# A change to a kernel

A Trainium2 kernel in Tile. Each change is traced through the code before it is run; then its result is given, and at the end why.

## The inputs

From the reference program:

~~~python
kernel_name = 'mk_seq_preln_d4_jaxref_r8_2dfd1f'
~~~

The reference program's inputs, by name, type and shape:

~~~text
L0_attn_x: float32 [4, 1024, 128]
L0_attn_Wq: float32 [128, 128]
L0_attn_Wk: float32 [128, 128]
L0_attn_Wv: float32 [128, 128]
L0_attn_Wb: float32 [128, 8]
L0_attn_ln_w: float32 [128]
L0_attn_ln_b: float32 [128]
L0_ffn_W1: float32 [128, 512]
L0_ffn_b1: float32 [512]
L0_ffn_quantum_phases: float32 [512]
L0_ffn_quantum_weights_real: float32 [512]
L0_ffn_quantum_weights_imag: float32 [512]
L0_ffn_W2: float32 [512, 128]
L0_ffn_b2: float32 [128]
L1_attn_W_Q: float32 [128, 128]
L1_attn_W_KV: float32 [128, 256]
L1_attn_W1: float32 [128, 128]
L1_attn_b1: float32 [128]
L1_attn_W2: float32 [128, 128]
L1_attn_b2: float32 [128]
L1_ffn_gate_w: float32 [128, 8]
L1_ffn_gate_b: float32 [8]
L1_ffn_expert_w: float32 [8, 128, 128]
L1_ffn_expert_b: float32 [8, 128]
L2_attn_Wq: float32 [128, 128]
L2_attn_bq: float32 [128]
L2_attn_Wk: float32 [128, 128]
L2_attn_bk: float32 [128]
L2_attn_Wv: float32 [128, 1024]
L2_attn_bv: float32 [1024]
L2_attn_gamma: float32 [128]
L2_attn_beta: float32 [128]
L2_ffn_W_r: float32 [128, 128]
L2_ffn_W_k: float32 [128, 128]
L2_ffn_W_v: float32 [128, 128]
L2_ffn_mu_r: float32 [128]
L2_ffn_mu_k: float32 [128]
L3_attn_q_w: float32 [128, 128]
L3_attn_k_w: float32 [128, 128]
L3_attn_v_w: float32 [128, 128]
L3_attn_out_w: float32 [128, 128]
L3_attn_out_b: float32 [128]
L3_ffn_w_gate: float32 [8, 128]
L3_ffn_w1: float32 [8, 128, 64]
L3_ffn_w2: float32 [8, 64, 128]
L3_ffn_w3: float32 [8, 128, 64]
L3_ffn_sw1: float32 [128, 128]
L3_ffn_sw2: float32 [128, 128]
L3_ffn_sw3: float32 [128, 128]
L3_ffn_expert_bias: float32 [8]
~~~

## The kernel

This version passes the check below. Parts that the changes do not touch are left out, as marked.

~~~python
import math
from contextlib import ExitStack
import concourse.bass as bass
import concourse.tile as tile
from concourse import mybir
from concourse._compat import with_exitstack
from concourse.masks import make_identity
F32 = mybir.dt.float32
AF = mybir.ActivationFunctionType
ALU = mybir.AluOpType
AX = mybir.AxisListType
PSUM = bass.MemoryType.PSUM
P = 128
NB, SEQ, D = 4, 1024, 128
TPB = SEQ // P
# ... lines 16 to 20 left out
class Net:
# ... lines 22 to 57 left out
    def tok(self, t, n=P):
# ... lines 59 to 72 left out
    def layernorm(self, twice=None):
        tc = self.tc
        with tc.tile_pool(name="ln", bufs=2) as pool, tc.tile_pool(name="ln_ps", bufs=4, space=PSUM) as ps:
# ... lines 76 to 81 left out
    def ln_moments(self, pool, b, twice=None):
# ... lines 83 to 85 left out
        s, q = self.ahead.pop(b)
# ... lines 87 to 101 left out
    def ln_roots(self, pool, bs):
# ... lines 103 to 106 left out
        for b in bs:
            del self.ahead[b]
        rs, nm = (pool.tile([P, len(bs), TPB], F32, tag=f"{t}{len(bs)}", name=t) for t in ("rs", "nm"))
        own = slice(bs[0], bs[-1] + 1)
        nc.scalar.activation(rs, self.sums[:, 1, own, :], AF.Sqrt, bias=self.eps, scale=1.0 / D)
        nc.vector.reciprocal(rs, rs)
        nc.vector.scalar_tensor_tensor(nm, self.sums[:, 0, own, :], -0.5, rs, ALU.mult, ALU.mult)
# ... lines 114 to 141 left out
    def ln_scale(self, pool, ps, b, by, twice=None):
# ... lines 143 to 145 left out
        for n in range(TPB // 4):
# ... lines 147 to 149 left out
            dst = self.tok(b * TPB + 4 * n, 512)
# ... lines 151 to 163 left out
    def l0_attn_load(self):
        nc = self.nc
        w = self.const.tile([P, 264], F32, tag="wkvb", name="wkvb")
# ... lines 167 to 170 left out
    def l0_attn(self):
        nc, tc = self.nc, self.tc
        wkvb, wq, ln_w, ln_b = self.l0
        H, HD, C = 8, 16, 32
        NS, LAG = SEQ // C, 15
        PARTS = (1, 4, 8, 12, 16, 20, 24, 28, 31)
        mm = nc.tensor.matmul
        tok = self.xnT.rearrange("p (c r) -> p c r", r=P)
        with ExitStack() as c_:
# ... lines 180 to 182 left out
            ld = dram.tile([NS, NB, H, C, C], F32, tag="ld", name="ld")
            td = dram.tile([NS, NB, H, C, C], F32, tag="td", name="td")
# ... lines 185 to 197 left out
            vk = one.tile([P, NS, H, 2 * HD], F32, tag="vk", name="vk")
            beta = one.tile([P, NS, H], F32, tag="beta", name="beta")
            rn = one.tile([P, NS, H], F32, tag="rn", name="rn")
            kns = ring(LAG + 2, [P, H, C], "kn")
# ... lines 202 to 205 left out
            pick = one.tile([P, 4, HD], F32, tag="pick", name="pick")
            bb = one.tile([P, NB], F32, tag="bb", name="bb")
            nbb = one.tile([P, NB], F32, tag="nbb", name="nbb")
            upper = one.tile([P, P], F32, tag="upper", name="upper")
            above = one.tile([P, C, C], F32, tag="above", name="above")
            clear(ups + kns)
            nc.gpsimd.memset(above, -1.0)
            nc.gpsimd.affine_select(
                out=above, in_=above, compare_op=ALU.is_gt, fill=0.0, base=0,
                pattern=[[-1, C], [1, C]], channel_multiplier=0,
            )
            def masks():
                nc.gpsimd.memset(bb, 1.0)
                band(bb, NB, 0, C, 0)
                nc.gpsimd.tensor_scalar_mul(nbb, bb, -1.0)
                nc.gpsimd.memset(upper, 1.0)
                band(upper.rearrange("p (b i) -> p b i", b=NB), NB, 0, C, C)
                nc.gpsimd.affine_select(
                    out=upper, in_=upper, compare_op=ALU.is_ge, fill=0.0, base=0,
                    pattern=[[1, P]], channel_multiplier=-1,
                )
            quarter = self.ident.rearrange("p (j v) -> p j v", j=4)
            nc.gpsimd.tensor_copy(pick, quarter[:, :, 0:HD])
            clear(Ss)
            for S in Ss:
                nc.gpsimd.tensor_scalar_mul(
# ... lines 232 to 238 stand in the diff
            def heads(a):
                return a.rearrange("p (h d) -> p h d", h=H)
            def spread(a):
                return a.unsqueeze(2).to_broadcast([P, H, HD])
            psc = c_.enter_context(tc.tile_pool(name="dns", bufs=1, space=PSUM))
            ptp = c_.enter_context(tc.tile_pool(name="dnt", bufs=1, space=PSUM))
            psp = c_.enter_context(tc.tile_pool(name="dnu", bufs=1, space=PSUM))
            psm = c_.enter_context(tc.tile_pool(name="dnm", bufs=2, space=PSUM))
            sp = psp.tile([P, 2, NB, 64], F32, tag="sp", name="sp")
            z = ups[0].rearrange("p a b -> p (a b)")
            def no_state():
                for g in range(2):
                    mm(
                        sp[:, g].rearrange("p a b -> p (a b)"), lhsT=z[:, 0:P], rhs=z, start=g == 0, stop=True,
                        skip_group_check=True,
                    )
            kT, qs, Ls, Ts, late = {}, {}, {}, {}, {}
            wide = psc.tile([P, 4, 512], F32, tag="sc", name="wide")
            srs, snm, s_, q_ = (two.tile([P, NB, TPB], F32, tag=f"n{i}", name=f"n{i}", bufs=1) for i in range(4))
            def combine(lo, hi):
                own = slice(lo, hi)
                self.ln_combine(two, self.st0[:, :, own, :], s_[:, :, own], q_[:, :, own])
                rs = srs[:, :, own]
# ... lines 262 to 268 stand in the diff
                xns[i] = xn = two.tile([P, NB, D], F32, tag="xn", name="xn")
                for b in range(NB):
                    rows = self.x[:, b * TPB + i, :]
                    sl, bl = srs[:, b, i : i + 1], snm[:, b, i : i + 1]
                    if i < 2:
                        nc.scalar.activation(xn[:, b, :], rows, AF.Identity, bias=bl, scale=sl)
                    else:
                        nc.gpsimd.tensor_scalar(xn[:, b, :], rows, sl, bl, ALU.mult, ALU.add)
            def turn(i):
                xn = xns.pop(i)
                for b in range(NB):
                    nc.tensor.transpose(xp[:, b, :], xn[:, b, :], self.ident)
                nc.scalar.copy(
                    tok[:, 4 * i : 4 * i + 4].rearrange("p c (b t) -> p b c t", b=NB),
# ... lines 283 to 316 stand in the diff
                own = rn[:, lo:hi, :]
                nc.scalar.activation(own, own, AF.Sqrt)
                nc.vector.tensor_scalar_max(own, own, 1e-12)
                nc.vector.reciprocal(own, own)
            def score(w, r, use):
                sc = wide[:, :, 2 * P * use : 2 * P * use + 2 * P]
                for g in range(2):
                    for j in range(4):
                        hr = slice(32 * j, 32 * j + 32)
                        mm(sc[:, j, g * P : g * P + P], lhsT=w[hr, g, :], rhs=r[hr, g, :], start=True, stop=True)
                return sc.rearrange("p j (g t) -> p j g t", g=2)
            def flip(c):
                kn = kns[c % len(kns)]
                nc.gpsimd.tensor_mul(kn[:, :, 0:HD], vk[:, c, :, 0:HD], spread(rn[:, c, :]))
                nc.gpsimd.tensor_mul(vk[:, c, :, 0:HD], kn[:, :, 0:HD], spread(beta[:, c, :]))
                tp = ptp.tile([P, 2, 2, P], F32, tag="tp", name="tp")
                for i, t in enumerate((kn, vk[:, c])):
                    for g in range(2):
                        nc.tensor.transpose(
                            tp[:, i, g, :], t[:, 4 * g : 4 * g + 4, :].rearrange("p a b -> p (a b)"), self.ident
                        )
                yield
                kt = two.tile([P, 2, P], F32, tag="kt", name="kt", bufs=LAG + 1)
                nc.scalar.copy(kt, tp[:, 0])
                bt = two.tile([P, 2, P], F32, tag="bt", name="bt", bufs=3)
                nc.scalar.copy(bt, tp[:, 1])
                kT[c] = (kt, bt)
            def gram(c):
                kt, bt = kT[c]
                sc = score(kt, bt, 0)
                yield
                kk = two.tile([P, H, P], F32, tag="kk", name="kk")
                nc.scalar.copy(kk.rearrange("p (j g) t -> p j g t", g=2), sc)
                for b in range(NB):
                    r = slice(C * b, C * b + C)
                    nc.sync.dma_start(ld[c, b].rearrange("h s t -> s h t"), kk[r, :, r])
                if c % 4 == 3:
                    Ls[c // 4] = L = two.tile([P, C, C], F32, tag="L", name="L", bufs=3)
                    nc.sync.dma_start(L, ld[c - 3 : c + 1].rearrange("c b h s t -> (c b h) s t"))
            def solve(n, part):
# ... lines 357 to 359 left out
                T, L = Ts[n], Ls[n]
# ... lines 361 to 370 left out
                if part == 7:
                    nc.vector.memset(T.rearrange("p a b -> p (a b)")[:, 0 : C * C : C + 1], 1.0)
                    nc.sync.dma_start(td[4 * n : 4 * n + 4].rearrange("c b h s t -> (c b h) s t"), T)
                    del Ls[n]
            def by_turns(runs):
                while runs:
                    runs = [r for r in runs if next(r, self) is not self]
                    yield
            def fetch(c):
                tb = tbs[c % len(tbs)]
                for b in range(NB):
                    r = slice(C * b, C * b + C)
                    nc.sync.dma_start(tb[r, :, r], td[c, b].rearrange("h s t -> s h t"))
            def query(n, g):
                if g == 0:
                    qs[n] = two.tile([P, 4, 2, P], F32, tag="qp", name="qp")
                pq = ptp.tile([P, 2, 2, P], F32, tag="tp", name="pq").rearrange("p a b c -> p (a b c)")
                mm(
                    pq, lhsT=wqp[:, 4 * g : 4 * g + 4, :].rearrange("p a b -> p (a b)"),
                    rhs=tok[:, 4 * n : 4 * n + 4], start=True, stop=True,
                )
                nc.scalar.copy(qs[n][:, :, g, :], pq.rearrange("p (c t) -> p c t", c=4))
            def apply(c):
                tb = tbs[c % len(tbs)]
                wp = psm.tile([P, 2, P], F32, tag="sm", name="wp")
                for g in range(2):
                    for j in range(4):
                        mm(
                            wp[32 * j : 32 * j + 32, g, :], lhsT=vk[:, c, 4 * g + j, :], rhs=tb[:, 2 * j + g, :],
# ... lines 400 to 402 left out
            def with_state(out, w, g, start=True):
                for b in range(NB):
                    r = slice(C * b, C * b + C)
                    mm(out[r, g, :], lhsT=w[:, g, r], rhs=Ss[c % 2][:, g, b, :], start=start, stop=True, skip_group_check=not start)
            def attend(c):
                sc = score(kT[c][0], qs[c // 4][:, c % 4], 1)
                mt = two.tile([P, H, P], F32, tag="mt", name="mt")
                nc.vector.tensor_mul(
                    mt.rearrange("p (j g) t -> p j g t", g=2), sc,
                    upper.unsqueeze(1).unsqueeze(2).to_broadcast([P, 4, 2, P]),
                )
                del kT[c]
                return mt
# ... lines 416 to 434 left out
            def norm(n):
                o, mv, rs = outs.pop(n)
# ... lines 437 to 445 left out
            def every(k):
                n = (slot - k) // 4
                return (n,) if (slot - k) % 4 == 0 and 0 <= n < NS // 4 else ()
            parts = {}
            for n in range(NS // 4):
                for i in range(8):
                    when = 4 * n - 10 + i
                    if n == 0:
                        when = -10 + i // 2
                    elif n == 1:
                        when = -6 + i
                    parts.setdefault(when, {}).setdefault(n, []).append(i)
            def several(n, own):
                for i in own:
                    yield from solve(n, i)
            for b in range(NB):
                for i in range(TPB):
                    nc.vector.bn_stats(self.st0[:, b, i, :], self.x[:, b * TPB + i, :])
                    if (b, i) == (NB - 1, 0):
                        combine(0, 1)
                        normalize(0)
                        turn(0)
                        project(0)
            combine(1, TPB)
            take_keys(0)
# ... lines 471 to 478 stand in the diff
                    next(first[c][k], None)
# ... lines 480 to 495 stand in the diff
            values(0)
            go(2, 1)
            normalize(2)
# ... lines 499 to 515 stand in the diff
                if 0 <= c + 2 < NS:
                    fetch(c + 2)
                for _ in cut:
                    pass
                if run:
                    mt = late.pop(c)
                    up = psm.tile([P, 2, 64], F32, tag="sm", name="up")
                    for g in range(2):
                        with_state(up, wus.pop(c) if g else wus[c], g)
                if 0 <= c + LAG + 1 < NS:
                    ahead.append(flip(c + LAG + 1))
                if 4 <= c + LAG < NS:
# ... lines 528 to 539 stand in the diff
                    ux = two.tile([P, 2, NB, 64], F32, tag="ux", name="ux")
                    for b in range(NB):
                        nc.scalar.mul(ux[:, :, b, :], up, nbb[:, b : b + 1])
                for step in ahead[0:1]:
                    next(step, None)
                if run:
                    u = ups[c % 2]
# ... lines 547 to 564 stand in the diff
                    for g in range(2):
                        mm(
                            sp[:, g].rearrange("p a b -> p (a b)"),
                            lhsT=kns[c % len(kns)][:, 4 * g : 4 * g + 4, :].rearrange("p a b -> p (a b)"),
                            rhs=ux[:, g].rearrange("p a b -> p (a b)"), start=False, stop=True, skip_group_check=True,
                        )
                    if c + 1 < NS:
                        for j in range(4):
                            r, d = slice(32 * j, 32 * j + HD), slice(HD * j, HD * j + HD)
                            nc.scalar.copy(Ss[(c + 1) % 2][r, :, :, d], sp[r, :, :, d])
                new = apply(c + 1) if 0 <= c + 1 < NS else None
                if run:
                    oT = psm.tile([P, 2, P], F32, tag="sm", name="oT")
                    for g in range(2):
                        for j in range(4):
                            mm(
                                oT[32 * j : 32 * j + 32, g, :], lhsT=u[:, 4 * g + j, :], rhs=mt[:, 2 * j + g, :],
                                start=True, stop=True,
                            )
                    ot = two.tile([P, 2, P], F32, tag="ot", name="ot")
                    nc.scalar.copy(ot, oT)
                if new is not None:
                    wus[c + 1] = wu = two.tile([P, 2, P], F32, tag="wu", name="wu")
                    nc.scalar.copy(wu, new)
                if 0 <= c + 2 < NS:
                    late[c + 2] = attend(c + 2)
                for g in range(2):
                    for i in every(g - 4):
                        query(i, g)
                if run:
                    op = psm.tile([P, 2, 64], F32, tag="sm", name="op")
                    for g in range(2):
                        with_state(op, qs[c // 4][:, c % 4], g, g == 0)
                    for g in range(2):
                        mm(
# ... lines 600 to 605 left out
                if 0 <= slot < TPB:
                    nc.gpsimd.tensor_add(of(slot), of(slot), ln_b.unsqueeze(1).to_broadcast([P, NB, D]))
                if slot in reloads:
                    reload(reloads.index(slot))
                if slot - 1 in reloads:
                    moments(reloads.index(slot - 1))
                if slot - 2 in reloads:
                    norm(reloads.index(slot - 2))
                if slot - 3 in reloads:
                    next_moments(reloads.index(slot - 3))
    def l0_ffn_load(self):
        W2 = self.w["L0_ffn_W2"]
        self.f0 = dict(
# ... lines 619 to 629 left out
    def l0_ffn(self, behind):
# ... lines 631 to 634 left out
        with ExitStack() as c_:
            ln = c_.enter_context(tc.tile_pool(name="f0l", bufs=2))
            few = c_.enter_context(tc.tile_pool(name="f0m", bufs=4))
            lps = c_.enter_context(tc.tile_pool(name="f0q", bufs=2, space=PSUM))
# ... lines 639 to 657 left out
            def chunk(n):
                act = two.tile([P, NF, 512], F32, tag="act", name="act")
                for c in range(NF):
                    hp = ph.tile([P, 512], F32, tag="hp", name="hp")
                    nc.tensor.matmul(
                        hp, lhsT=f["W1"][:, c * P : (c + 1) * P], rhs=self.tok(4 * n, 512), start=True, stop=True
# ... lines 664 to 711 left out
    def l1_attn(self):
# ... lines 713 to 716 left out
        with ExitStack() as c_:
# ... lines 718 to 722 left out
            def project(bs, few, ln, lps, ps):
                by = self.ln_roots(few, bs)
                if bs[0] == 0:
                    self.l1_mask(ln, mask)
                for b, m in zip(bs, by):
                    self.ln_scale(ln, lps, b, m)
                    for s in range(0, SEQ, 512):
                        for dst, cols in ((kT, slice(0, 128)), (vT, slice(128, 256))):
                            pp = ps.tile([P, 512], F32, tag="pp" if ps.name == "f0k" else "hp", name="pp")
                            nc.tensor.matmul(
                                pp, lhsT=wkv[:, cols], rhs=self.tok(b * TPB + s // P, 512), start=True, stop=True
                            )
                            at = dst[:, s // CH : (s + 512) // CH, b, :]
                            px = pp.rearrange("p (c t) -> p c t", t=CH)
                            if dst is kT:
                                nc.vector.tensor_copy(at, px)
                            else:
                                nc.scalar.copy(at, px)
            self.l0_ffn(project)
# ... lines 742 to 745 left out
        with tc.tile_pool(name="l1o", bufs=2) as two, tc.tile_pool(name="l1q", bufs=2, space=PSUM) as ps:
# ... lines 747 to 754 left out
            b2p = ps.tile([1, D], F32, tag="two", name="b2p", bufs=1)
# ... lines 756 to 758 left out
            bp = ps.tile([P, D], F32, tag="two", name="bp", bufs=1)
            nc.tensor.matmul(bp, lhsT=self.ones[0:1, :], rhs=b2r, start=True, stop=True)
            b2 = two.tile([P, D], F32, tag="b2", name="b2", bufs=1)
            nc.vector.tensor_copy(b2, bp)
            for n in range(NB * SEQ // 512):
                hp = ps.tile([P, 512], F32, tag="hp", name="hp")
                nc.tensor.matmul(hp, lhsT=qw, rhs=self.tok(4 * n, 512), start=True, stop=True)
# ... lines 766 to 783 left out
    def l1_rounds(self, keep, kT, vT, mask):
# ... lines 785 to 791 left out
        mm = nc.tensor.matmul
        bad = keep.tile([1, 1], mybir.dt.int32, tag="bad", name="bad")
        with ExitStack() as c_:
# ... lines 795 to 812 left out
            class Chunk:
# ... lines 814 to 821 left out
                def gram(self):
                    self.gp = sq(pgr, "gr")
                    mm(self.gp, lhsT=self.k, rhs=self.k, start=True, stop=True)
# ... lines 825 to 832 left out
                def h_corr(self, first):
                    if first:
                        self.hp = sq(php, "hp")
                    mm(self.hp, lhsT=self.dh, rhs=self.gam, start=first, stop=not first)
                def h_main(self, start, stop):
                    if start:
                        self.hp = sq(php, "hp")
                    mm(self.hp, lhsT=W1, rhs=self.k, start=start, stop=stop)
# ... lines 841 to 845 left out
                def dy_gram(self):
                    ep = sq(pgr, "gr")
                    mm(ep, lhsT=self.dy, rhs=self.dy, start=True, stop=True)
                    self.dlt = sq(two, "dlt")
                    nc.vector.tensor_mul(self.dlt, ep, mask)
                def y_corr(self):
                    self.yp = sq(pyp, "yp")
                    mm(self.yp, lhsT=self.dr, rhs=self.lam, start=True, stop=False)
                def y_main(self, start=False):
                    if start:
                        self.yp = sq(pgr, "gr")
                    mm(self.yp, lhsT=W2, rhs=self.a, start=start, stop=True)
# ... lines 858 to 873 left out
                def a_gram(self):
                    self.lp = sq(pgr, "gr")
                    mm(self.lp, lhsT=self.a, rhs=self.a, start=True, stop=True)
# ... lines 877 to 879 left out
                def dp_corr(self):
                    self.dp = sq(pyp, "dp")
                    mm(self.dp, lhsT=self.dlt, rhs=self.last_ar[:, 0:P], start=True, stop=False)
                def dp_main(self, start=False):
                    if start:
                        self.dp = sq(pgr, "gr")
                    mm(self.dp, lhsT=self.dy, rhs=W2T, start=start, stop=True)
# ... lines 887 to 905 left out
            q.gram()
# ... lines 907 to 921 left out
            for c in range(NC):
# ... lines 923 to 962 left out
                ahead("gram")
                ahead("gamma")
                u1 = sq(pyp, "dp")
                mm(u1, lhsT=q.kr, rhs=q.dh, start=True, stop=True)
# ... lines 967 to 971 left out
                mm(u2, lhsT=q.ar[:, 0:P], rhs=q.dr, start=True, stop=True)
                ahead("h_main", True, False)
                ub = ptr.tile([P, 2], F32, tag="tr", name="ub")
                mm(ub, lhsT=q.dh, rhs=both, start=True, stop=True)
# ... lines 976 to 981 left out
                mm(u3, lhsT=q.dr, rhs=q.ar, start=True, stop=True)
# ... lines 983 to 987 left out
            mm(tp, lhsT=self.ones[:, 0:1], rhs=most.rearrange("p c i q -> p (c i q)"), start=True, stop=True)
# ... lines 989 to 1002 left out
    def l1_steps(self, kT, vT):
# ... lines 1004 to 1007 left out
        with tc.tile_pool(name="stc", bufs=1) as one, tc.tile_pool(name="st", bufs=2) as two, tc.tile_pool(
# ... lines 1009 to 1020 left out
    def l1_step(self, ps, sb, k, v):
# ... lines 1022 to 1032 left out
        nc.scalar.activation(s, hp, AF.Sigmoid, bias=B1)
# ... lines 1034 to 1045 left out
        for i, t in enumerate((a, g, dy, k)):
# ... lines 1047 to 1071 left out
    def gates(self, pool, psum, w, bias, t0=0, n=NT):
        nc, E = self.nc, 8
        gp = psum.tile([P, n, E], F32, tag="gp", name="gp", bufs=1)
        for t in range(n):
            nc.tensor.matmul(gp[:, t, :], lhsT=self.tok(t0 + t), rhs=w, start=True, stop=True)
# ... lines 1077 to 1090 left out
    def l1_ffn(self):
# ... lines 1092 to 1094 left out
        with ExitStack() as c:
            ln = c.enter_context(tc.tile_pool(name="f1l", bufs=2))
            lps = c.enter_context(tc.tile_pool(name="f1q", bufs=2, space=PSUM))
# ... lines 1098 to 1103 left out
            ps = c.enter_context(tc.tile_pool(name="f1p", bufs=2, space=PSUM))
            def weights(b):
# ... lines 1106 to 1109 left out
                sm = one.tile([P, TPB], F32, tag="sm", name="sm")
                nc.vector.tensor_reduce(sm, g, axis=AX.X, op=ALU.add)
                z = one.tile([P, TPB], F32, tag="z", name="z")
                nc.vector.tensor_scalar(z, sm, 0.0, None, ALU.is_equal)
                nc.vector.tensor_add(sm, sm, z)
                nc.vector.reciprocal(sm, sm)
                nc.vector.tensor_mul(g, g, sm.unsqueeze(2).to_broadcast([P, TPB, E]))
                return g
            def biases(b, g):
# ... lines 1119 to 1122 left out
                for n in range(TPB // 4):
                    bp = ps.tile([P, 4, D], F32, tag="bp", name="bp", bufs=1)
                    nc.tensor.matmul(
                        bp.rearrange("p a b -> p (a b)"), lhsT=gT,
                        rhs=eb[:, 4 * n : 4 * n + 4, :].rearrange("p a b -> p (a b)"), start=True, stop=True,
                    )
                    self.add_four(b * TPB + 4 * n, bp)
            def tile_of(t, g):
                xs = self.x[:, t, :]
                eps = []
                for h in range(2):
                    ep = ps.tile([P, 4, D], F32, tag="ep", name="ep", bufs=3)
                    nc.tensor.matmul(
                        ep.rearrange("p a b -> p (a b)"), lhsT=self.tok(t),
# ... lines 1137 to 1157 left out
    def padded(self, pool, tag, src, H, HD):
# ... lines 1159 to 1161 left out
        nc.gpsimd.tensor_copy(t[:, :, 0:HD], src.rearrange("p (h d) -> p h d", h=H))
        return t
    def attentions(self):
# ... lines 1165 to 1168 left out
        LAG = 11
# ... lines 1170 to 1172 left out
        class Layer:
            def __init__(self, H, HD, scale, first, ws):
                self.H, self.HD, self.scale, self.first = H, HD, scale, first
# ... lines 1176 to 1178 left out
        with ExitStack() as c:
# ... lines 1180 to 1183 left out
            sm = c.enter_context(tc.tile_pool(name="ats", bufs=4, space=PSUM))
# ... lines 1185 to 1188 left out
            vp = sm.tile([P, P], F32, tag="sm", name="vp")
            nc.tensor.matmul(vp, lhsT=self.ones[0:1, :], rhs=row, start=True, stop=True)
            vrow = one.tile([P, P], F32, tag="vrow", name="vrow")
            nc.vector.tensor_copy(vrow, vp)
# ... lines 1193 to 1196 left out
            ends = M * TURNS + LAG + 1
# ... lines 1198 to 1201 left out
            cp = sm.tile([P, 1], F32, tag="sm", name="cp")
# ... lines 1203 to 1228 left out
            state = [dict(q=qring[m % 3], k=kring[m % 3]) for m in range(M)]
            batch = [dict() for _ in range(2 * NB)]
            for m, st in enumerate(state):
                L = st["L"] = two_ if m < three.first else three
# ... lines 1233 to 1237 left out
            def pair(name):
                return [pap.tile([P, 512], F32, tag="pa", name=name) for _ in range(2)]
# ... lines 1240 to 1251 left out
            def value(n):
                ba = batch[n]
                L, b = ba["L"], ba["b"]
                pv = products("pv", lambda i: self.tok(b * TPB + i), L.wv)
                cut = TPB // 2 * L.H
                v = [vring[n % 2][:, i * cut : i * cut + cut, 0 : L.HD] for i in range(2)]
                pv = [p.rearrange("p (i d) -> p i d", d=L.HD) for p in pv]
# ... lines 1259 to 1262 left out
                row = vrow.rearrange("p (h d) -> p h d", h=L.H).unsqueeze(1).to_broadcast([P, 4, L.H, L.HD])
# ... lines 1264 to 1270 left out
            def project(n, name):
                ba = batch[n]
                L, b = ba["L"], ba["b"]
                w_, col_ = (L.wk, L.kcol) if name == "k" else (L.wq, L.qcol)
                ba[name] = t = wide(name)
                pp = pair("pp")
                for i in range(2):
                    nc.tensor.matmul(pp[i], lhsT=w_, rhs=self.tok(b * TPB + 4 * i, 512), start=True, stop=True)
                lo, hi = halves(t)
                if col_ is None:
                    nc.scalar.copy(lo, pp[0])
                    nc.vector.tensor_copy(hi, pp[1])
                else:
                    nc.scalar.activation(lo, pp[0], AF.Identity, bias=col_)
                    if n < 2:
                        nc.scalar.activation(hi, pp[1], AF.Identity, bias=col_)
                    else:
                        nc.vector.tensor_scalar_add(hi, pp[1], col_)
            def spread(m, name):
                st = state[m]
                t, src, L = st[name], st["ba"][name], st["L"]
                for j in range(4):
                    h = 4 * st["g"] + j
                    nc.sync.dma_start(t[32 * j : 32 * j + L.HD, :], src[h * L.HD : (h + 1) * L.HD, :])
                if name == "q" and m >= 3:
# ... lines 1296 to 1299 left out
                    if three.first <= m < three.first + 3:
                        for j in range(4):
                            nc.sync.dma_start(
                                t[32 * j + L.HD : 32 * j + ONE, :].rearrange("p (a b) -> p a b", a=4),
# ... lines 1304 to 1342 left out
            def scan(m, turn, hp):
                st = state[m]
                i, n = turn // 2, turn % 2
                bm = maxima(m)
                pa = pair("pa")
                def score(j):
                    r = slice(32 * j, 32 * j + 32)
# ... lines 1350 to 1364 left out
            def scan_alone(m, turn):
                st = state[m]
                i, n = turn // 2, turn % 2
                bm = maxima(m)
                banks = [bank() for _ in range(4)] if n else pair("pa") + pair("pa")
                for j in range(4):
                    r = slice(32 * j, 32 * j + 32)
# ... lines 1372 to 1377 left out
            def weigh(m, turn, js, banks):
                st = state[m]
                n, kc = turn // TPB, turn % TPB
                es = st.setdefault("es", {})
                if turn not in es:
                    es[turn] = two.tile([P, 4, 512], F32, tag="es", name="es", bufs=3)
                for j, pb in zip(js, banks):
                    r = slice(32 * j, 32 * j + 32)
# ... lines 1386 to 1389 left out
                def exps():
                    for j, pb in zip(js, banks):
                        nc.scalar.activation(es[turn][:, j, :], pb, AF.Exp, scale=st["L"].scale)
                return exps
            def bank(name="pb"):
                return sm.tile([P, 512], F32, tag="sm", name=name)
            def gather(m, turn, alone):
                st = state[m]
                g, H = st["g"], st["L"].H
                n, kc = turn // TPB, turn % TPB
                if turn == 0:
                    st["oT"] = two.tile([P, SEQ], F32, tag="oT", name="oT")
                es, po = st["es"].pop(turn), bank("po")
# ... lines 1403 to 1407 left out
                own = st["oT"][:, n * 512 : (n + 1) * 512]
                if alone:
                    if kc == 0:
                        nc.vector.tensor_copy(own, po)
                    else:
                        nc.vector.tensor_add(own, po, own)
                elif kc == 0:
                    nc.scalar.copy(own, po)
                else:
                    part = two.tile([P, 512], F32, tag="part", name="part", bufs=3)
                    nc.scalar.copy(part, po)
                    nc.gpsimd.tensor_add(own, own, part)
            jobs = {}
            def at(turn, rnd, what, *args):
                jobs.setdefault((turn, rnd), []).append((what, args))
            def collect(m):
# ... lines 1424 to 1427 left out
                for j in range(4):
                    h = 4 * g + j
                    nc.sync.dma_start(ba["o"][h * L.HD : (h + 1) * L.HD, :], st["oT"][32 * j : 32 * j + L.HD, :])
                    nc.sync.dma_start(ba["s"][h : h + 1, :], st["oT"][32 * j + ONE : 32 * j + ONE + 1, :])
            def heads(n):
                ba = batch[n]
                b, H, HD = ba["b"], 8, 16
# ... lines 1435 to 1444 left out
                def turn():
                    ov = o.rearrange("p (s r) -> p r s", r=8)
                    tp = turned("tp2", lambda r: ov[:, r, :])
                    ob = wide("w0").rearrange("p (h r d) -> p h r d", h=H, r=8)
                    for i in range(2):
                        own = slice(4 * i, 4 * i + 4)
                        nc.vector.tensor_mul(
                            ob.rearrange("p h r d -> p r h d")[:, own], tp[i].rearrange("p (r h d) -> p r h d", r=4, h=H),
                            rec[:, own].unsqueeze(3).to_broadcast([P, 4, H, HD]),
                        )
                    nc.gpsimd.tensor_add(xs, xs, ob.rearrange("p h r d -> p h (r d)"))
                return weights, turn
            def mixed_heads(n):
                ba = batch[n]
                b, H, HD = ba["b"], 16, 8
# ... lines 1460 to 1464 left out
                four = [slice(0, 4), slice(4, 8)]
                def weights():
# ... lines 1467 to 1469 left out
                    for i, s in enumerate(four):
# ... lines 1471 to 1473 left out
                def turn():
                    tp = turned("tp2", lambda i: o[:, i * P : i * P + P])
                    for i, s in enumerate(four):
                        nc.vector.tensor_mul(
                            att[:, s].rearrange("p i (h d) -> p i h d", h=H), tp[i].rearrange("p (i h d) -> p i h d", i=4, h=H),
                            rec[:, s].unsqueeze(3).to_broadcast([P, 4, H, HD]),
                        )
# ... lines 1481 to 1484 left out
                def out():
                    pr = products("pr", lambda i: oo[:, i, :], a3["wo"])
                    for i, s in enumerate(four):
                        nc.vector.tensor_add(xs[:, s], pr[i].rearrange("p (i d) -> p i d", i=4), xs[:, s])
                return weights, turn, back, out
# ... lines 1490 to 1527 left out
            def flip(b, key):
                tp = turned("lt", lambda i: key["xn"][:, i, :])
                nc.scalar.copy(self.tok(b * TPB, 512), tp[0])
                nc.vector.tensor_copy(self.tok(b * TPB + 4, 512), tp[1])
            def shift(b, key, step, half):
                gp = nc.gpsimd
                xb = self.tok(b * TPB, SEQ)
# ... lines 1535 to 1539 left out
                own, prev, full = slice(at_, hi), slice(at_ - 1, hi - 1), slice(lo, hi)
                if step == 0:
                    gp.tensor_sub(k[:, own], xb[:, own], xb[:, prev])
# ... lines 1543 to 1546 left out
                elif step == 2:
                    gp.tensor_add(r[:, own], r[:, own], xb[:, prev])
                elif step == 3:
                    gp.tensor_scalar(k[:, full], k[:, full], mk, None, ALU.mult)
                else:
                    gp.tensor_add(k[:, own], k[:, own], xb[:, prev])
            def receptance(key):
                rp = products("rp", lambda i: key["mr"][:, i * P : i * P + P], wr)
                key["r"] = wide("w3")
                for r, p in zip(halves(key["r"]), rp):
# ... lines 1557 to 1565 left out
            def squares(key, half):
                s = slice(512 * half, 512 * half + 512)
                nc.gpsimd.tensor_mul(key["ka"][:, s], key["ka"][:, s], key["ka"][:, s])
            def values(key):
                vp = products("vp", lambda i: key["ka"][:, i * P : i * P + P], wh)
                for r, p in zip(halves(key["r"]), vp):
                    nc.vector.scalar_tensor_tensor(r, r, 1.0, p, ALU.add, ALU.mult)
# ... lines 1573 to 1577 left out
            def finish(n):
                for i, step in enumerate((heads if n < NB else mixed_heads)(n)):
                    at(batch[n]["last"] + LAG + 21 + 2 * i, 1, step)
            for n in range(2 * NB):
                L, t = batch[n]["L"], batch[n]["first"] * TURNS
                batch[n]["last"] = u = t + (L.G - 1) * TURNS
                if 0 < n < 2 * NB - 1:
                    at(u + 4, 1, project, n + 1, "k")
                    at(u + 7, 1, project, n + 1, "q")
                if n != 1:
                    at(t + 4, 1, value, n)
                at(u + LAG + TURNS + 2, 1, finish, n)
                if n < NB:
                    f, b, key = u + LAG + 23, n, [{}, {}]
# ... lines 1592 to 1597 left out
                    at(f + 12, 1, flip, b, key[0])
# ... lines 1599 to 1602 left out
                    at(f + 26, 1, squares, key[1], 0)
                    at(f + 26, 1, squares, key[1], 1)
                    at(f + 28, 1, values, key[1])
# ... lines 1606 to 1613 left out
                    at(f + 38, 1, flip, b, key[0])
            for m in range(M):
# ... lines 1616 to 1625 left out
                at(t + LAG + TURNS + 1, 1, collect, m)
            for i in range(2):
                at((three.first - 2 + 2 * i) * TURNS + LAG + 5, 1, sums_last, i)
            ready(0)
            for name in ("k", "q"):
                project(0, name)
                spread(0, name)
            for i, (what, args) in enumerate(((project, (1, "k")), (project, (1, "q")), (value, (1,)))):
                at(6 + i, 1, what, *args)
            for i, (what, args) in enumerate(((ready_v, (0,)), (ready_m, ()), (ready, (1,)), (ready, (2,)), (ready_v, (1,)))):
# ... lines 1636 to 1645 left out
            def flipped(b):
                tp = turned("lt", lambda i: normed[b][:, i, :])
                nc.scalar.copy(self.tok(b * TPB, 512), tp[0])
                nc.vector.tensor_copy(self.tok(b * TPB + 4, 512), tp[1])
# ... lines 1650 to 1654 left out
            def do(t, rnd):
                for what, args in jobs.pop((t, rnd), ()):
                    what(*args)
            t = 0
            while t < ends or jobs:
                w = t - LAG
# ... lines 1661 to 1681 left out
    def l2_attn_load(self):
        self.a2 = dict(
            wq=self.mat("L2_attn_Wq"), wk=self.mat("L2_attn_Wk"), wv=self.mat("L2_attn_Wv"),
            gamma=self.col("L2_attn_gamma"), beta=self.col("L2_attn_beta"),
# ... lines 1686 to 1692 left out
    def l3_attn_load(self):
        self.a3 = dict(
# ... lines 1695 to 1697 left out
    def l3_ffn_load(self):
# ... lines 1699 to 1702 left out
        self.f3 = dict(
            gate=self.mat("L3_ffn_w_gateT"), w13=w13,
# ... lines 1705 to 1708 left out
    def ranks(self, pool, s, n):
# ... lines 1710 to 1712 left out
        for i in range(n):
            for r, op in ((slice(0, i), ALU.is_ge), (slice(i + 1, n), ALU.is_gt)):
# ... lines 1715 to 1720 left out
    def l3_ffn(self):
        nc, tc, f = self.nc, self.tc, self.f3
        E, HID = 8, 64
        self.layernorm()
        with ExitStack() as c:
            one = c.enter_context(tc.tile_pool(name="f3c", bufs=1))
            two = c.enter_context(tc.tile_pool(name="f3", bufs=2))
            ps = c.enter_context(tc.tile_pool(name="f3p", bufs=2, space=PSUM))
            def shared(n):
                gp = ps.tile([P, 512], F32, tag="pa", name="gp_")
                nc.tensor.matmul(gp, lhsT=f["s1"], rhs=self.tok(4 * n, 512), start=True, stop=True)
                up = ps.tile([P, 512], F32, tag="pb", name="up")
                nc.tensor.matmul(up, lhsT=f["s3"], rhs=self.tok(4 * n, 512), start=True, stop=True)
# ... lines 1734 to 1745 left out
            score = self.gates(one, ps, f["gate"], None)
# ... lines 1747 to 1809 left out
            for q in range(NT * 2 // 4):
# ... lines 1811 to 1829 left out
                sg = two.tile([P, 4, HID], F32, tag="sg", name="sg")
                nc.scalar.activation(sg, ri[:, :, 0:HID], AF.Silu)
                nc.gpsimd.tensor_mul(sg, sg, ri[:, :, HID:])
                for i in range(4):
                    n = 4 * q + i
                    nc.tensor.matmul(
                        ph, lhsT=z[:, n, :, :].rearrange("p a b -> p (a b)"), rhs=sg[:, i, :],
# ... lines 1837 to 1850 left out
    def run(self):
# ... lines 1852 to 1860 left out
        self.layernorm(twice=(self.a2["gamma"], self.a2["beta"]))
# ... lines 1862 to 1864 left out
        for sl in (slice(TPB, 2 * TPB), slice(2 * TPB, 3 * TPB), slice(3 * TPB, 4 * TPB), slice(1, TPB), slice(0, 1)):
# ... lines 1866 to 1869 left out
def kernel(**inputs):
# ... lines 1871 to 1873 left out
    laid = dict(inputs)
# ... lines 1875 to 1884 left out
    for name, a in laid.items():
# ... lines 1886 to 1895 left out
~~~

## The check

Each version is built for the chip and then run in the instruction-level simulator with its race detector on. The run must end, and the outputs must be finite and agree with the reference within bounds. A version can fail by a data race, a semaphore race, a deadlock, NaN or inf, wrong values, a read of memory that it has not written, or a refusal by the build. The simulator fills memory that was never written with NaN and refuses most reads of bytes that still belong to an earlier tile. Tile gives a tile its slot at its first write; tiles of one tag take their slots in the order in which the code first writes them, while other ready work may be reordered; a deadlock over slots is found when the kernel is built.

## Change 1, to the kernel above

~~~diff
--- before.py
+++ after.py
@@ -232,7 +232,7 @@
                     S.rearrange("p g b (j v) -> p (g b) j v", j=4),
                     quarter[:, :, HD:].unsqueeze(1).to_broadcast([P, 2 * NB, 4, HD]), -1.0,
                 )
-            nc.gpsimd.memset(vk[:, 0:4, :, HD:], 0.0)
+            nc.gpsimd.memset(vk[:, 0:8, :, HD:], 0.0)
             clear(tbs)
             nc.gpsimd.memset(wqp, 0.0)
             nc.gpsimd.tensor_copy(wqp[:, :, 0:HD], wq.rearrange("p (h d) -> p h d", h=H))
@@ -262,7 +262,7 @@
                 nc.scalar.activation(rs, q_[:, :, own], AF.Sqrt, bias=self.eps, scale=1.0 / D)
                 nc.vector.reciprocal(rs, rs)
                 nc.vector.scalar_tensor_tensor(snm[:, :, own], s_[:, :, own], -0.5, rs, ALU.mult, ALU.mult)
-            xns, sgs, vs, sqs = {}, {}, {}, {}
+            xns, sgs, vs, sqs, vbs = {}, {}, {}, {}, {}
             xp = sp.rearrange("p a b c -> p (a b c)").rearrange("p (b t) -> p b t", b=NB)
             beside = wide[:, :, 2 * P :]
             def normalize(i):
@@ -283,34 +283,33 @@
                     xp.rearrange("p b (c t) -> p b c t", c=4),
                 )
             def project(i):
-                bp = psm.tile([P, 4, H], F32, tag="sm", name="bp")
+                vbs[i] = [psm.tile([P, 2, 136], F32, tag="sm", name="vp") for _ in range(2)]
                 for j in range(4):
-                    mm(beside[:, j, :], lhsT=tok[:, 4 * i + j], rhs=wkvb[:, 0:256], start=True, stop=True)
-                    mm(bp[:, j, :], lhsT=tok[:, 4 * i + j], rhs=wkvb[:, 256:264], start=True, stop=True)
-                sgs[i] = bp
+                    mm(beside[:, j, 0:P], lhsT=tok[:, 4 * i + j], rhs=wkvb[:, 0:P], start=True, stop=True)
+                    mm(vbs[i][j // 2][:, j % 2, :], lhsT=tok[:, 4 * i + j], rhs=wkvb[:, P:], start=True, stop=True)
             def take_keys(i):
                 c4 = slice(4 * i, 4 * i + 4)
                 nc.scalar.copy(vk[:, c4, :, 0:HD], beside[:, :, 0:P].rearrange("p c (h d) -> p c h d", h=H))
                 sqs[i] = sq = two.tile([P, 4, H, HD], F32, tag="on", name="sq", bufs=3)
                 nc.gpsimd.tensor_mul(sq, vk[:, c4, :, 0:HD], vk[:, c4, :, 0:HD])
+            def gate(i):
+                sgs[i] = sg = two.tile([P, 1024], F32, tag="mt", name="sg")[:, 0 : 4 * 136].rearrange("p (c d) -> p c d", c=4)
+                for k, vp in enumerate(vbs[i]):
+                    nc.scalar.activation(sg[:, 2 * k : 2 * k + 2, :], vp, AF.Sigmoid)
             def strengths(i):
-                nc.scalar.activation(beta[:, 4 * i : 4 * i + 4, :], sgs.pop(i), AF.Sigmoid)
-            def gate(i):
-                sg = two.tile([P, 1024], F32, tag="mt", name="sg")[:, 0 : 4 * P].rearrange("p (c d) -> p c d", c=4)
-                nc.scalar.activation(sg, beside[:, :, P:], AF.Sigmoid)
+                nc.vector.tensor_copy(beta[:, 4 * i : 4 * i + 4, :], sgs[i][:, :, P:])
+            def gated(i):
                 vs[i] = v = two.tile([P, 4, D], F32, tag="on", name="v", bufs=3)
-                nc.vector.tensor_mul(v, beside[:, :, P:], sg)
+                for k, vp in enumerate(vbs.pop(i)):
+                    own = slice(2 * k, 2 * k + 2)
+                    nc.vector.tensor_mul(v[:, own, :], vp[:, :, 0:P], sgs[i][:, own, 0:P])
+                del sgs[i]
             def values(i):
                 c4 = slice(4 * i, 4 * i + 4)
                 nc.gpsimd.tensor_mul(
                     vk[:, c4, :, HD:], vs.pop(i).rearrange("p c (h d) -> p c h d", h=H),
                     beta[:, c4, :].unsqueeze(3).to_broadcast([P, 4, H, HD]),
                 )
-            def take(i):
-                take_keys(i)
-                gate(i)
-                strengths(i)
-                values(i)
             def squares(i):
                 nc.vector.tensor_reduce(rn[:, 4 * i : 4 * i + 4, :], sqs.pop(i), axis=AX.X, op=ALU.add)
             def inverse_norms(lo, hi):
@@ -471,8 +470,10 @@
             normalize(1)
             squares(0)
             inverse_norms(0, 4)
+            gate(0)
             strengths(0)
             turn(1)
+            gated(0)
             first = [(flip(c), gram(c)) for c in range(4)]
             def go(c, k, end=False):
                 if end:
@@ -480,16 +481,13 @@
                 else:
                     next(first[c][k])
             go(0, 0)
-            gate(0)
             go(0, 0, True)
             go(1, 0)
             go(0, 1)
-            project(1)
             go(1, 0, True)
             go(0, 1, True)
             go(2, 0)
             go(1, 1)
-            take(1)
             go(2, 0, True)
             go(1, 1, True)
             go(3, 0)
@@ -499,17 +497,60 @@
             go(3, 0, True)
             go(2, 1, True)
             go(3, 1)
+            project(1)
+            go(3, 1, True)
+            take_keys(1)
+            squares(1)
+            inverse_norms(4, 8)
+            gate(1)
+            strengths(1)
+            gated(1)
             turn(2)
-            squares(1)
-            go(3, 1, True)
-            inverse_norms(4, 8)
-            pieces = dict(zip((-12, -11, -9, -7, -5, -3), range(2, TPB)))
+            takes = dict(zip((-12, -11, -9, -7, -6, -4), range(2, TPB)))
+            projects = {k - 1: i for k, i in takes.items()}
+            masks_at, norms = -10, {-10: (8, 16), -3: (16, NS)}
+            for slot in range(3 - LAG, -2):
+                c = slot
+                cut = by_turns([several(n, parts[slot][n]) for n in sorted(parts.get(slot, ()))])
+                for _ in cut:
+                    pass
+                if slot - 1 in takes:
+                    squares(takes[slot - 1])
+                if slot in norms:
+                    inverse_norms(*norms[slot])
+                f, g = flip(c + LAG + 1), gram(c + LAG) if c + LAG > 3 else None
+                if g:
+                    next(g)
+                next(f)
+                if g:
+                    next(g, None)
+                next(f, None)
+                if slot == 3 - LAG:
+                    values(1)
+                    project(2)
+                    normalize(3)
+                if slot - 1 in takes:
+                    values(takes[slot - 1])
+                if slot in takes:
+                    own = takes[slot]
+                    take_keys(own)
+                    gate(own)
+                    strengths(own)
+                    gated(own)
+                if slot in projects and slot > 2 - LAG:
+                    turn(projects[slot])
+                    project(projects[slot])
+                    if projects[slot] + 1 < TPB:
+                        normalize(projects[slot] + 1)
+                if slot == masks_at:
+                    masks()
+                for g in range(2):
+                    for i in every(g - 4):
+                        query(i, g)
             reloads = [NS - TPB - 1 + i for i in range(TPB - 1)] + [NS]
-            for slot in range(3 - LAG, NS + 4):
+            no_state()
+            for slot in range(-2, NS + 4):
                 c = slot
-                own = pieces.get(slot)
-                if slot == -2:
-                    no_state()
                 cut = by_turns([several(n, parts[slot][n]) for n in sorted(parts.get(slot, ()))])
                 run = 0 <= c < NS
                 ahead = []
@@ -528,12 +569,6 @@
                     ahead.append(gram(c + LAG))
                 for step in ahead[0:1]:
                     next(step)
-                if slot == -12:
-                    normalize(3)
-                if slot == -10:
-                    masks()
-                if own:
-                    project(own)
                 for step in ahead[1:]:
                     next(step)
                 if run:
@@ -547,18 +582,6 @@
                     nc.scalar.mul(u[:, :, 0:HD], heads(up.rearrange("p g d -> p (g d)")), -1.0)
                 for step in ahead[1:]:
                     next(step, None)
-                if own:
-                    take(own)
-                if slot - 1 in pieces:
-                    squares(pieces[slot - 1])
-                    if pieces[slot - 1] == 3:
-                        inverse_norms(8, 16)
-                    if pieces[slot - 1] == TPB - 1:
-                        inverse_norms(16, NS)
-                if slot + 1 in pieces:
-                    turn(pieces[slot + 1])
-                if slot + 2 in pieces and pieces[slot + 2] > 3:
-                    normalize(pieces[slot + 2])
                 if slot - 2 in reloads:
                     root(reloads.index(slot - 2))
                 if run:
~~~

### Trace

1. The diff, in order.
   - The memset of `vk[..., HD:]` grows from chunks 0:4 to 0:8.
   - A dict `vbs` is added.
   - `project` puts keys in `beside[:, j, 0:P]` and values plus beta in two PSUM "sm" tiles [P,2,136].
   - `gate` applies Sigmoid to those tiles into an "mt" tile. `strengths` copies beta from it, the new `gated` makes `v` (tag "on"), and `take` goes.
   - The prologue is reordered.
   - A new loop covers slots -12..-3, with `takes`, `projects` and `norms`.
   - The main loop starts at -2, `no_state()` stands before it, and its `pieces` branches go.

2. Memset. `flip(c)` transposes all of `vk[:, c]`, HD: part included. In the new loop at slot -12, `next(f)` runs `flip(4)`, while `values(1)` stands below it. Does `flip(4)` read unwritten bytes? `memset(vk[:, 0:8, :, HD:], 0.0)` covers chunk 4. These columns become rows of `bt`, and `score(kt, bt, 0)` multiplies them by the HD: rows of `kt`, which come from `kns`, passed to `clear`. Zero times zero there; `flip(5)` at -11 sees real values. Either way the product is finite and zero.

3. Shapes in `project`. A [P,2,136] F32 tile is 272*4 = 1088 bytes, inside one 2 KiB bank. `wkvb[:, P:]` is 264-128 = 136 columns, matching `[:, j % 2, :]`. Banks: `wide` 4, "tp" 1, `sp` 1, "sm" 2, total 8. Two groups share a bank, each a single start/stop matmul. The Trainium skill's PSUM page says `first_mm` clears bits and not data, so j=1 does not harm the result of j=0. The same holds for `beside` next to gram's scores in `wide`: in the prologue `go(3, 1)`, `project(1)`, `go(3, 1, True)` leaves the score data intact.

4. Does holding both "sm" slots deadlock? `project(i)` takes both; `gated(i)` holds the last reads.
   - `project(0)` to `gated(0)`: the remaining `bn_stats`, `combine`, `take_keys`, `normalize`, `squares`, norms, `gate`, `strengths`, `turn`. None takes "sm"; `turn` uses `xp` in `sp`.
   - `project(1)` to `gated(1)`: likewise.
   - Slot -12: `project(2)`, take 2 with `gated(2)`, then `project(3)`. Slot -11 has `gated(3)`.
   - `projects` gives -10:4, -8:5, -7:6, -5:7; `takes` gives -9:4, -7:5, -6:6, -4:7. At -7 take 5 precedes `project(6)`.
   - `query` uses "tp". `apply`, `up`, `oT` and `op` occur only from slot -2 on.
   No waiting cycle over "sm" appears. Each `take_keys(i)` also precedes `project(i+1)`, so `beside` is never overwritten unread.

5. `gate`. The tile [P,1024] is cut to 544 columns and viewed as (4,136); each half is written by one ScalarE Sigmoid from PSUM. `strengths` reads columns P: of both halves after both writes. `gated` multiplies `vp[:, :, 0:P]` (the one PSUM input) by SBUF `sgs`, legal on VectorE. ScalarE and VectorE both read a "vp" bank, but the multiply depends on the Sigmoid's output for that tile, so those reads are ordered. `vbs.pop` and `del sgs[i]` come after the last use. Numerically v*sigmoid(v) and sigmoid(beta) are as before.

6. Tag "on", 3 slots: sq0, v0, then `values(0)` before `project(1)`; sq1 is consumed by `squares(1)`; v1 lives until `values(1)` at -12. Then sq2 and v2 live to -11, where `squares(2)` and `values(2)` precede sq3 and v3. At most two of these are live. Tag "mt", 2 slots: each sg ends in `gated`, and the first `mt` comes from `attend(0)` at -2.

7. Are `rn`, `beta` and `vk` ready for each flip? `flip(c + 16)`:
   - -12: chunk 4, after `inverse_norms(4, 8)` and `strengths(1)`.
   - -8: chunk 8; `squares(2)` at -11 and `squares(3)` at -10 precede `inverse_norms(8, 16)` at -10, placed after `squares` in that slot.
   - -4: chunk 12, covered, `values(3)` at -10.
   - 0: chunk 16; `squares(7)` at -3 precedes `inverse_norms(16, NS)` in the same slot, and `values(7)` is also at -3.
   No read precedes its writer.

8. Normalising and turning: `normalize(3)` at -12, then `turn(3)`, `normalize(4)`; `turn(4)` -10, `turn(5)` -8, `turn(6)` -7, `turn(7)` -5. Each `xns.pop(i)` finds its key, and at most two "xn" tiles live. `no_state()` writes `sp` after `turn(7)`'s copy; that bank's later user is tracked as a same-tile access.

9. Generators at the loop seam. Slot -3 runs `flip(13)` and `gram(12)`; slot -2 runs `flip(14)` and `gram(13)`, with `kT[13]` stored by the second `next(f, None)`. `gram` is guarded by `c + LAG > 3`, so chunk 3 (done in the prologue) is not repeated. Inside a slot gram's bt read is traced before the new bt; bufs=3 suffices. `parts` begins at -10: n=0 ends at -7, n=1 runs -6..1 across the seam, `Ls[1]` from `gram(7)` at -8. L live at slot 0: n=1,2,3, three slots of bufs=3.

10. What the new loop leaves out: `fetch(c + 2)` starts at c=-2 anyway, `attend(c + 2)` likewise, `apply(c + 1)` at -1. `query(0, 0)` falls at -4 and `query(0, 1)` at -3, both kept in the new loop; `every` reads the same enclosing `slot`. `masks()` at -10 precedes `upper` at -2. Reuse of `g`: the generator is finished before `for g in range(2)`. No printed line still calls `take` or `pieces`.

11. Space: no new SBUF tag, and every reused tag keeps its size. Left-out inner lines of `solve` are not altered.

12. Weighing: the riskiest new access is `flip(4)` reading `vk[:, 4, :, HD:]` before `values(1)`, closed by the memset over 0:8; next is the double hold of "sm", closed by `gated(i)` preceding each later "sm" tile. No fault is found, and the forecast is that the version passes.

Verdict before the run: it passes the check (chance of passing: 90 in 100).

### Result

The version passed the check.

## Why change 1 passed

A near version produced NaN or inf:

~~~text
NonfiniteError: tp_416 has 16384 nan elements, 50%
~~~

From that version to this one:

~~~diff
--- before.py
+++ after.py
@@ -233,5 +233,5 @@
                     quarter[:, :, HD:].unsqueeze(1).to_broadcast([P, 2 * NB, 4, HD]), -1.0,
                 )
-            nc.gpsimd.memset(vk[:, 0:4, :, HD:], 0.0)
+            nc.gpsimd.memset(vk[:, 0:8, :, HD:], 0.0)
             clear(tbs)
             nc.gpsimd.memset(wqp, 0.0)
~~~

The easiest place to break is chunk 4. At slot -12 the new loop runs `next(f)` on `flip(4)`, which transposes all of `vk[:, c]`. The value columns of chunks 4 to 7 are first written with real data by `values(1)`, which the code places later in that slot. The line that keeps this right is `nc.gpsimd.memset(vk[:, 0:8, :, HD:], 0.0)`; by slot -11, `flip(5)` comes after `values(1)`.

The near version stopped its memset at chunk 4, so that transpose took NaN. The message fits: `tp[:, 1]` holds 128 * 256 = 32768 elements, and the 16 value columns of each 32-column head become 64 of 128 rows, 64 * 256 = 16384, or 50%. The message names only `tp_416`, so chunk 4 is the likely chunk, worked out from the order of the code.

With zeros the early transpose is harmless. In `score(kt, bt, 0)` those rows meet rows of `kt` made from the columns of `kns` that `clear(ups + kns)` zeroes. The deciding rule, that the simulator fills memory that was never written with NaN, comes from the check's description. Before the change `take(1)` ran `values(1)` in the prologue, ahead of any `flip(4)`, so a memset of 0:4 sufficed.

The trace in hindsight. Step 2 decided it: it put `flip(4)` ahead of `values(1)` at slot -12 and closed the read with the wider memset, which is exactly what the near version lacks. Recounts agree: the PSUM pools fill 4 + 1 + 1 + 2 = 8 banks, `projects` runs -13:2, -12:3, -10:4, -8:5, -7:6, -5:7, and `L` tiles 1, 2 and 3 are live at slot 0 against `bufs=3`.

The pass settles the doubts over both "sm" slots being held and over the generators at the loop seam. Step 2 relied on `clear`, whose body is left out, and step 11 on the left-out lines of `solve`. Nothing about the chip is settled; that is not run.

To carry over. When a change moves a producer such as `values(1)` behind a read that takes the whole tile, check that the initial memset covers every chunk read before the first real write, and that zeros there cancel in the product that follows.
